# A change to a kernel

A Trainium2 kernel in raw Bass. Each change is traced through the code before it is run; then its result is given, and at the end why.

## The inputs

From the reference program:

~~~python
kernel_name = 'mk_hybrid_d1_jaxref_r8_1a0f43'
~~~

The reference program's inputs, by name, type and shape:

~~~text
L0_attn_a_x: float32 [2, 1024, 256]
L0_attn_a_Wq: float32 [256, 256]
L0_attn_a_Wk: float32 [256, 256]
L0_attn_a_Wv: float32 [256, 256]
L0_attn_a_Wo: float32 [256, 256]
L0_attn_b_attn_norm_w: float32 [256]
L0_attn_b_Wq: float32 [256, 256]
L0_attn_b_Wk: float32 [256, 256]
L0_attn_b_Wv: float32 [256, 256]
L0_attn_b_conv_q: float32 [256, 4]
L0_attn_b_conv_k: float32 [256, 4]
L0_attn_b_conv_v: float32 [256, 4]
L0_attn_b_Wbeta: float32 [32, 256]
L0_attn_b_out_norm_w: float32 [256]
L0_attn_b_Wout: float32 [256, 256]
L0_attn_b_mlp_norm_w: float32 [256]
L0_attn_b_Wgate: float32 [704, 256]
L0_attn_b_Wup: float32 [704, 256]
L0_attn_b_Wdown: float32 [256, 704]
L0_ffn_w_up_q: int32 [1024, 256]
L0_ffn_w_up_scale: float32 [1024, 4]
L0_ffn_b_up: float32 [1024]
L0_ffn_w_up_lora_a: float32 [256, 16]
L0_ffn_w_up_lora_b: float32 [16, 1024]
L0_ffn_w_down_q: int32 [256, 1024]
L0_ffn_w_down_scale: float32 [256, 16]
L0_ffn_b_down: float32 [256]
L0_ffn_w_down_lora_a: float32 [1024, 16]
L0_ffn_w_down_lora_b: float32 [16, 256]
~~~

## The kernel

This version passes the check below. Parts that the changes do not touch are left out, as marked.

~~~python
import concourse.bass as bass
from concourse import mybir
from contextlib import ExitStack
F32 = mybir.dt.float32
BF16 = mybir.dt.bfloat16
I32 = mybir.dt.int32
ACT = mybir.ActivationFunctionType
ALU = mybir.AluOpType
AX = mybir.AxisListType
B, T, D = 2, 1024, 256
H, DK = 32, 8
W = 128
NB = T // W
BT = B * W
KT = D // 128
HH = D // 128
HPH = H // HH
FF = 1024
FT = FF // 128
RANK = 16
QBLK = 64
INTER = 704
IT = (INTER + 127) // 128
TAPS = 4
C = 4
NC_ = W // C
VH = 2
VR = DK // VH
PAIRS_K = [(i, j) for i in range(1, C) for j in range(i)]
PAIRS_Q = [(i, j) for i in range(C) for j in range(i + 1)]
NPK, NPQ = len(PAIRS_K), len(PAIRS_Q)
PIECE_PAIRS = [(0, 0), (0, 1), (1, 0), (1, 1), (0, 2), (2, 0)]
SROWS = DK * len(PIECE_PAIRS)
MROW = SROWS
PADROW = SROWS + 3
BIG = 1e30
LOG_EXP_SET = "natural_log_exp_and_others"
LN_EPS, RMS_EPS, L2_MIN2 = 1e-5, 1e-6, 1e-24
HALF = FT // 2
# ... lines 40 to 47 stand in the diff
    with ExitStack() as ctx:
        def sb(name, shape, dt=F32):
            return ctx.enter_context(nc.sbuf_tensor(name, shape, dt))
        def sem(name):
            return ctx.enter_context(nc.semaphore(name))
        q_pieces = nc.dram_tensor("q_pieces", (NB, 3, HH, 128, B, W), BF16, kind="Internal").ap()
        k_pieces = nc.dram_tensor("k_pieces", (3, HH, 128, B, W + T), BF16, kind="Internal").ap()
        lane_q = nc.dram_tensor("lane_q", (B, HH, 128, W), F32, kind="Internal").ap()
        lane_k = nc.dram_tensor("lane_k", (B, HH, 128, W), F32, kind="Internal").ap()
        lane_v = nc.dram_tensor("lane_v", (B, HH, 128, W), F32, kind="Internal").ap()
        lane_o = nc.dram_tensor("lane_o", (B, HH, 128, W), F32, kind="Internal").ap()
        ident = sb("ident", [128, 128])
        ones = sb("ones", [128, 128])
        head_sum = sb("head_sum", [128, 128])
        to_lanes = sb("to_lanes", [128, B * HH, 128])
        edge_mask_f = sb("edge_mask_f", [128, 2 * SUB])
        tri_mask_f = sb("tri_mask_f", [128, 2 * W])
        identb = sb("identb", [128, 128], BF16)
        edge_mask = sb("edge_mask", [128, 2 * SUB], BF16)
        tri_mask = sb("tri_mask", [128, 2 * W], BF16)
        stack_cols = sb("stack_cols", [128, 2])
        eps = sb("eps", [128, 6])
        wqkv_a = sb("wqkv_a", [128, KT, 3 * D])
        wo_a = sb("wo_a", [128, KT, D])
        wqkv_b = sb("wqkv_b", [128, KT, 3 * D])
        wbeta = sb("wbeta", [128, KT, B, 128])
        wout_b = sb("wout_b", [128, KT, D])
        wgu = sb("wgu", [128, KT, 2 * INTER])
        wdown_b = sb("wdown_b", [128, IT, D])
        norm_w = sb("norm_w", [128, 3, KT])
        conv_w = sb("conv_w", [128, 3, HH, TAPS])
# ... lines 79 to 113 left out
        q_stack = sb("q_stack", [128, 2, HPH, W], BF16)
        k_stack = sb("k_stack", [128, 2, HPH, 2 * W], BF16)
        v_ext = sb("v_ext", [128, B, 2, H, VE])
        mx = sb("mx", [128, NG, HPH])
        nmx = sb("nmx", [128, NG, HPH])
        mpieces = sb("mpieces", [128, NG, 5, HPH], BF16)
        m_rows = sb("m_rows", [3 * HPH, 2, W], BF16)
        probs = sb("probs", [128, 3, 2 * 2 * W])
        o_rows = tok_c[:].rearrange("p b d -> p (b d)")
        rden = sb("rden", [128, HPH])
# ... lines 124 to 150 left out
        quant_in = sem("quant_in")
        lora_in = sem("lora_in")
        lora_prod = sem("lora_prod")
        lora_added = sem("lora_added")
        consts_cast = sem("consts_cast")
        weights_scaled = sem("weights_scaled")
        zeroed = sem("zeroed")
        pad_out = sem("pad_out")
        x_loaded = sem("x_loaded")
        x_used = sem("x_used")
        vstep = sem("vstep")
        astep = sem("astep")
        gstep = sem("gstep")
        x_again = sem("x_again")
        vars_next = sem("vars_next")
        rstd_next = sem("rstd_next")
        tok_next_ready = sem("tok_next_ready")
        turned_next = sem("turned_next")
        feat_next = sem("feat_next")
        v_kept = sem("v_kept")
        vars_ready = sem("vars_ready")
        rstd_ready = sem("rstd_ready")
        tok_ready = sem("tok_ready")
        turned = sem("turned")
        feat_ready = sem("feat_ready")
        qkv_done = sem("qkv_done")
        piece1 = sem("piece1")
        rest1 = sem("rest1")
        piece2 = sem("piece2")
        piece3 = sem("piece3")
# ... lines 181 to 186 stand in the diff
        max_done = sem("max_done")
        mpieces_ready = sem("mpieces_ready")
        m_turned = sem("m_turned")
        m_copied = sem("m_copied")
        m_in = [sem("m_in0"), sem("m_in1")]
        scores2 = sem("scores2")
        exp_done = sem("exp_done")
        pv_done = sem("pv_done")
        o_copied = sem("o_copied")
        o_turned = sem("o_turned")
        o_scaled = sem("o_scaled")
        wo_done = sem("wo_done")
        x1_ready = sem("x1_ready")
        x1b_ready = sem("x1b_ready")
        hid_done = sem("hid_done")
        hid_ready = sem("hid_ready")
        ffn_done = sem("ffn_done")
        x2_ready = sem("x2_ready")
        z_ready = sem("z_ready")
        projb_done = sem("projb_done")
        raw_ready = sem("raw_ready")
        beta_ready = sem("beta_ready")
        beta_exp = sem("beta_exp")
        conv_ready = sem("conv_ready")
        silu_ready = sem("silu_ready")
        sq_ready = sem("sq_ready")
        ss_done = sem("ss_done")
        rn_ready = sem("rn_ready")
        unit_ready = sem("unit_ready")
        prod_ready = sem("prod_ready")
# ... lines 217 to 222 left out
        held = sem("held")
        scanned = sem("scanned")
        terms_ready = sem("terms_ready")
        o_ready = sem("o_ready")
        o_out = sem("o_out")
        o_in = sem("o_in")
        osq_ready = sem("osq_ready")
        oss_done = sem("oss_done")
        ors_ready = sem("ors_ready")
        on_ready = sem("on_ready")
        wout_done = sem("wout_done")
        y_ready = sem("y_ready")
        xy_ready = sem("xy_ready")
        var_c_ready = sem("var_c_ready")
        rstd_c_ready = sem("rstd_c_ready")
        tok_c_ready = sem("tok_c_ready")
        turned_c = sem("turned_c")
        feat_c_ready = sem("feat_c_ready")
        gu_done = sem("gu_done")
        gate_ready = sem("gate_ready")
        act_ready = sem("act_ready")
        mlp_half = sem("mlp_half")
        mlp_done = sem("mlp_done")
        x3_ready = sem("x3_ready")
        x3b_ready = sem("x3b_ready")
        hid_c_done = sem("hid_c_done")
        hid_c_ready = sem("hid_c_ready")
        ffn_c_half = sem("ffn_c_half")
        ffn_c_done = sem("ffn_c_done")
        out_ready = sem("out_ready")
# ... lines 253 to 259 stand in the diff
            (wqkv_a[:], a["wqkv_a"].rearrange("(k p) n -> p k n", p=128)),
            (wo_a[:], a["wo_a"].rearrange("(k p) n -> p k n", p=128)),
            (b_up[:], a["b_up"]),
            (b_dn[:], a["b_dn"].broadcast_to([128, D])),
            (conv_w[:], a["conv_w"]),
            (wqkv_b[:], a["wqkv_b"].rearrange("(k p) n -> p k n", p=128)),
            (wbeta[:], a["wbeta"].rearrange("(k p) b n -> p k b n", p=128)),
            (norm_w[:], a["norm_w"]),
            (wout_b[:], a["wout_b"].rearrange("(k p) n -> p k n", p=128)),
            (wgu[:], a["wgu"].rearrange("(k p) n -> p k n", p=128)),
        ]
        consts = [(ident[:], a["ident"]), (ones[:], a["ones"]), (head_sum[:], a["head_sum"]),
                  (to_lanes[:], a["to_lanes"]), (edge_mask_f[:], a["edge_mask"]),
                  (tri_mask_f[:], a["tri_mask"]), (stack_cols[:], a["stack_cols"]), (eps[:], a["eps"])]
        q_up = k_stack[:, 0].rearrange("p a b -> p (a b)").bitcast(I32)
        q_dn = k_stack[:, 1].rearrange("p a b -> p (a b)").bitcast(I32)
        s_up = lane_buf[:, 0:KT * FF]
        s_dn = lane_buf[:, KT * FF:KT * FF + FT * D]
        lora_a_up = sqk[0:RANK, 0, 0:D]
        lora_b_dn = sqk[0:RANK, 0, D:2 * D]
        lora_b_up = hid[0:RANK, 0:4, :].rearrange("p a b -> p (a b)")
        lora_a_dn = hid[0:RANK, 4:8, :].rearrange("p a b -> p (a b)")
        block = ctx.enter_context(nc.Block())
        def terms_of(engine, cs, steps=range(C)):
            qc = q_l[:].rearrange("p k (c i) -> p i c k", i=C)
            n_c = cs.stop - cs.start
            for i in steps:
                for v in range(VR):
                    engine.tensor_tensor(out_terms[:, v, :, i, 0:DK], state[:, cs, v, :, C], qc[:, i, cs, :], ALU.mult)
                last = engine.tensor_tensor(
                    out_terms[:, :, :, i, DK:DK + C],
                    mm_[:, i, :, cs].rearrange("p j (o c) -> p o c j", o=1).broadcast_to([128, VR, n_c, C]),
# ... lines 292 to 294 left out
        def _(sp):
# ... lines 296 to 301 left out
            for half in range(128 // QBLK):
                rows = slice(half * QBLK, (half + 1) * QBLK)
                for k in range(KT):
                    sp.dma_start(s_up[rows, k * FF:(k + 1) * FF],
                                 a["s_up"][2 * k + half:2 * k + half + 1, :].broadcast_to([QBLK, FF])
                                 ).then_inc(quant_in, 16)
                for k in range(FT):
                    sp.dma_start(s_dn[rows, k * D:(k + 1) * D],
                                 a["s_dn"][2 * k + half:2 * k + half + 1, :].broadcast_to([QBLK, D])
                                 ).then_inc(quant_in, 16)
            for dst, src in [(lora_a_up, a["lora_a_up"]), (lora_b_dn, a["lora_b_dn"]),
                             (lora_b_up, a["lora_b_up"]), (lora_a_dn, a["lora_a_dn"])]:
                sp.dma_start(dst, src).then_inc(lora_in, 16)
            sp.wait_ge(zeroed, 1)
            for p in range(3):
                for hh in range(HH):
                    sp.dma_start(k_pieces[p, hh, :, :, 0:W],
                                 q_stack[:, 0, 0:B, :]).then_inc(pad_out, 16)
            sp.wait_ge(pad_out, 16 * 3 * HH)
            sp.wait_ge(stack_init, 2)
            def load_x(n, after_c):
                if after_c:
                    sp.wait_ge(held, n - 1)
                sp.dma_start(x_next[:], x_v[bass.ds(n, 1)].rearrange("n p b d -> (n p) b d")).then_inc(x_loaded, 16)
            def load_residual(n):
                sp.wait_ge(x_used, n + 1)
                sp.dma_start(x_in[:], x_v[bass.ds(n, 1)].rearrange("n p b d -> (n p) b d")).then_inc(x_again, 16)
            def load_stacks(n, g):
                b, hh = divmod(g, HH)
                for r, (i, j) in enumerate(PIECE_PAIRS):
                    rows = slice(r * DK, (r + 1) * DK)
                    sp.dma_start(q_stack[rows, g % 2], q_pieces[bass.ds(n, 1), i, hh, :, b, :].rearrange(
                        "n (h d) t -> d (n h) t", d=DK)).then_inc(stacks_in[g % 2], 16)
# ... lines 335 to 343 stand in the diff
                    sp.dma_start(q_pieces[bass.ds(n, 1), p].rearrange("n h p b t -> p (n h) b t"),
                                 pieces[:, 0, p, :].rearrange("p (h b t) -> p h b t", h=HH, b=B)
                                 ).then_inc(pieces_out, 16)
                    for hh in range(HH):
                        sp.dma_start(k_pieces[p, hh, :, :, bass.ds(n * W + W, W)],
                                     pieces[:, 1, p, hh * BT:(hh + 1) * BT].rearrange("p (b t) -> p b t", b=B)
                                     ).then_inc(pieces_out, 16)
            def load_max(n, g):
                sp.wait_ge(m_copied, n * NG + g + 1)
                for j in range(3):
                    sp.dma_start(q_stack[MROW + j:MROW + j + 1, g % 2], m_rows[j * HPH:(j + 1) * HPH, g % 2, :]
                                 ).then_inc(m_in[g % 2], 16)
            def outputs_out(n):
                sp.wait_ge(o_ready, n + 1)
                sp.dma_start(lane_o.rearrange("b hh (h v) t -> (b hh h) (v t)", v=VR),
                             o_l.rearrange("p v c i -> p (v c i)")).then_inc(o_out, 16)
            def outputs_in(n, front):
                sp.wait_ge(o_out, n * 16 + 16)
                for hh in range(HH):
                    if hh and front:
                        sp.wait_ge(pieces_out, n * 144 + 432)
                    sp.dma_start(o_t[:, hh], lane_o[:, hh].rearrange("b p t -> p b t")).then_inc(o_in, 16)
            def to_lanes_dma(n, after_c):
                sp.wait_ge(unit_ready, n * 2 + 2)
                sp.wait_ge(silu_ready, n * 3 + 3)
                for s, dst in enumerate((lane_q, lane_k, lane_v)):
                    for hh in range(HH):
                        sp.dma_start(dst[:, hh].rearrange("b p t -> p b t"),
                                     conv[:, s, hh * BT:(hh + 1) * BT].rearrange("p (b t) -> p b t", b=B)
                                     ).then_inc(lanes_out, 16)
                sp.wait_ge(lanes_out, n * 96 + 96)
                if after_c:
                    sp.wait_ge(wout_done, n)
                for src, dst in ((lane_q, q_l), (lane_k, k_l)):
                    sp.dma_start(dst[:].rearrange("p k t -> p (k t)"),
                                 src.rearrange("b hh (h o d) t -> (b hh h) o (d t)", o=1, d=DK)
                                 .broadcast_to([B * H, VH, DK * W])).then_inc(lanes_in, 16)
                sp.dma_start(v_l[:].rearrange("p k t -> p (k t)"),
                             lane_v.rearrange("b hh (h v) t -> (b hh h) (v t)", v=VR)).then_inc(lanes_in, 16)
            def body(t, scan=True, following=True, front=True):
                n = t + 1
                if front:
                    load_x(t + 2, scan)
                if following:
                    for g in range(2):
                        load_max(n, g)
                    for g in range(2, NG):
                        sp.wait_ge(scores2, n * N_UNITS + (g - 1) * UPG)
                        load_stacks(n, g)
                    load_max(n, 2)
                if front:
                    pieces_to_dram(t + 2)
                if following:
                    load_max(n, 3)
                if scan:
                    outputs_out(t)
                    outputs_in(t, front)
                if front:
                    if not scan:
                        sp.wait_ge(pieces_out, (t + 2) * 144 + 144)
# ... lines 404 to 409 stand in the diff
                if scan:
                    sp.wait_ge(out_ready, t + 1)
                    sp.dma_start(out_v[bass.ds(t, 1)].rearrange("n p b d -> (n p) b d"), z_c[:]
                                 ).then_inc(out_stored, 16)
            load_x(0, False)
            load_residual(0)
            pieces_to_dram(0)
# ... lines 417 to 422 stand in the diff
            body(NB - 2, front=False)
            body(NB - 1, following=False, front=False)
            sp.wait_ge(out_stored, 16 * NB + 16)
        @block.gpsimd
        def _(pool):
            pool.memset(q_stack[:], 0.0).then_inc(zeroed, 1)
            pool.memset(v_ext[:], 0.0).then_inc(gstep, 1)
            pool.wait_ge(gstep, 1)
            pool.memset(v_ext[:, :, :, :, DK:DK + 1], 1.0).then_inc(zeroed, 1)
            pool.memset(raw[:], 0.0).then_inc(zeroed, 1)
            pool.memset(mpieces[:], 0.0).then_inc(zeroed, 1)
            pool.memset(tm[:], 0.0).then_inc(zeroed, 1)
            pool.memset(mm_[:], 0.0).then_inc(zeroed, 1)
            pool.memset(state[:], 0.0).then_inc(zeroed, 1)
            pool.sem_clear(gstep)
            steps = 0
            def done(ins):
                nonlocal steps
                steps += 1
                ins.then_inc(gstep, 1)
                pool.wait_ge(gstep, steps)
            def first_terms(n):
                pool.wait_ge(scanned, n + 1)
                terms_of(pool, slice(0, NC_ // 2)).then_inc(terms_ready, 1)
            def ffn_bias(n):
                pool.wait_ge(x1_ready, n + 1)
                pool.wait_ge(tok_ready, n * 3 + 2)
                for b in range(B):
                    last = pool.tensor_tensor(x1[:, b], x1[:, b], b_dn[:], ALU.add)
                last.then_inc(x1b_ready, 1)
# ... lines 453 to 460 left out
            def til(n):
# ... lines 462 to 464 left out
                for j in range(C):
                    for i in range(j, C):
                        dst = first[:, :, :, i, DK] if j == 0 else tmp_v[:, :, :, i]
                        last = pool.tensor_tensor(dst, tm[:, :, i, j:j + 1].broadcast_to([128, NC_, VR]),
# ... lines 469 to 475 left out
            def body(t, scan=True, following=True):
                nonlocal steps
                steps = 0
                if scan:
# ... lines 480 to 482 left out
                if scan:
# ... lines 484 to 488 left out
            body(-1, scan=False)
# ... lines 490 to 494 left out
        def _(act):
# ... lines 496 to 534 left out
                    act.copy(pieces[:, s, 0], bank[6 + s][:]).then_inc(piece1, 1)
            def piece_second(n):
                for s in range(2):
                    act.wait_ge(rest1, n * 2 + s + 1)
                    act.copy(pieces[:, s, 1], rest[:, s]).then_inc(piece2, 1)
            def values_keep(n):
                act.wait_ge(qkv_done, n * 3 + 3)
                act.copy(v_next[:].rearrange("p b d -> p (b d)"), bank[2][:]).then_inc(v_kept, 1)
            def values_out(n):
                act.wait_ge(v_kept, n + 1)
                for b in range(B):
                    last = act.copy(v_ext[:, b, 1, :, 0:DK], v_next[:, b].rearrange("p (h d) -> p h d", d=DK))
                last.then_inc(v_done, 1)
            def max_rows(n, g):
                act.wait_ge(m_turned, n * NG + g + 1)
                act.copy(m_rows[:, g % 2], bank_b[0:3 * HPH, 0:W]).then_inc(m_copied, 1)
            def exp_of(n, g, v):
                u = g * UPG + v
                act.wait_ge(scores2, n * N_UNITS + u + 1)
                act.activation(probs[:, u % 3], score_bank[u % 3][:], ACT.Exp,
                               scale=float(DK) ** -0.5).then_inc(exp_done, 1)
            def out_rows(n, g):
                act.wait_ge(pv_done, n * NG + g + 1)
                if g:
                    act.wait_ge(o_turned, n * NG + g)
                act.copy(o_rows, bank[5][:]).then_inc(o_copied, 1)
            def attention(n, after_c, front):
                for pair in range(NG // 2):
                    g = 2 * pair
                    if pair and front:
                        piece_second(n + 1)
# ... lines 566 to 574 stand in the diff
                        exp_of(n, g + 1, v)
                    out_rows(n, g + 1)
                    if pair == 0 and front:
                        turn_next(n + 1)
                        piece_first(n + 1, after_c)
                        values_keep(n + 1)
                done(act.copy(v_ext[:, :, 0, :, 0:DK], v_ext[:, :, 1, :, 0:DK]))
                if front:
                    values_out(n + 1)
                turn_a(n, 1)
            def ffn_start(n):
                norm_a(n, 1)
                turn_a(n, 2)
            def ffn(n, lo, hi):
                for i in range(lo, hi):
                    act.wait_ge(hid_done, n * FT + i + 1)
                    act.activation(hid[:, i, :], bank[1 + i % 2][:, 0:BT], ACT.Relu,
                                   bias=b_up[:, i:i + 1]).then_inc(hid_ready, 1)
            def norms_z(n):
                norm_a(n, 2)
                act.wait_ge(z_ready, n + 1)
                for b in range(B):
                    done(act.activation(sq[:], z[:, b], ACT.Square, accum_out=lnv[:, b:b + 1]))
                rsqrt(rstd[:], lnv[:], lnt[:], 1, 1.0 / D).then_inc(sq_rstd, 1)
            def beta_exp_of(n):
                act.wait_ge(projb_done, n * 4 + 1)
                act.activation(beta_l[:], bank[4][:, 0:W], ACT.Exp, scale=-1.0).then_inc(beta_exp, 1)
            def raw_of(n, s):
                act.wait_ge(projb_done, n * 4 + s + 2)
                for hh in range(HH):
# ... lines 605 to 650 left out
            def body(t, scan=True, following=True, front=True):
# ... lines 652 to 654 left out
                if scan:
                    hold(t)
                if following:
                    attention(n, scan, front)
                    ffn_start(n)
                    ffn(n, 0, 2)
                if scan:
# ... lines 662 to 664 left out
                if scan:
# ... lines 666 to 668 left out
                if scan:
# ... lines 670 to 677 left out
                if scan:
# ... lines 679 to 682 left out
                if scan:
# ... lines 684 to 686 left out
                if scan:
# ... lines 688 to 690 left out
                if scan:
                    gate_of(t, 4)
                if following:
                    silu_twice(n, 2)
                if scan:
                    gate_of(t, 5)
                nc.scalar.preload_act_table_set(LOG_EXP_SET)
                if following:
                    l2_norms(n)
                if scan:
                    norm_c(t)
                if following:
                    pairs_out(n)
                if scan:
                    turn_c(t, 2)
                    ffn_c(t, 0, FT)
                act.sem_clear(astep)
            act.wait_ge(consts_in, 16 * len(consts))
            act.wait_ge(weights_in, 16 * (len(plain) + IT))
            nc.scalar.preload_act_table_set(LOG_EXP_SET)
            norm_next(0)
            turn_next(0)
            piece_first(0, False)
            values_keep(0)
            values_out(0)
            piece_second(0)
            act.sem_clear(astep)
            body(-1, scan=False)
            with act.Fori(0, NB - 2) as t:
                body(t)
            body(NB - 2, front=False)
# ... lines 722 to 730 stand in the diff
            dve.wait_ge(consts_in, 16 * len(consts))
            dve.tensor_copy(identb[:], ident[:])
            dve.tensor_copy(edge_mask[:], edge_mask_f[:])
            dve.tensor_copy(tri_mask[:], tri_mask_f[:]).then_inc(consts_cast, 1)
            dve.wait_ge(quant_in, 16 * (2 + 2 * (KT + FT)))
            dve.scalar_tensor_tensor(out=w_up[:].rearrange("p k n -> p (k n)"), in0=q_up, scalar=-7.5,
                                     in1=s_up, op0=ALU.add, op1=ALU.mult)
            dve.scalar_tensor_tensor(out=w_dn[:].rearrange("p k n -> p (k n)"), in0=q_dn, scalar=-7.5,
                                     in1=s_dn, op0=ALU.add, op1=ALU.mult).then_inc(vstep, 1)
            dve.wait_ge(vstep, 1)
            dve.wait_ge(lora_prod, 1)
            for k in range(KT):
                for c in range(2):
                    w = w_up[:, k, c * 512:(c + 1) * 512]
                    dve.tensor_tensor(w, w, bank[2 * k + c][:], ALU.add)
            for k in range(FT // 2):
                w = w_dn[:, 2 * k:2 * k + 2, :].rearrange("p a n -> p (a n)")
                dve.tensor_tensor(w, w, bank[4 + k][:], ALU.add).then_inc(lora_added, 1)
            dve.wait_ge(weights_in, 16 * (len(plain) + IT))
            for k in range(KT):
                for w, i in ((wqkv_b[:, k], 0), (wbeta[:, k], 0), (wout_b[:, k], 1), (wgu[:, k], 2)):
                    last = dve.tensor_scalar(w, w, norm_w[:, i, k:k + 1], None, ALU.mult)
            last.then_inc(weights_scaled, 1)
            dve.wait_ge(zeroed, 7)
            dve.wait_ge(pad_out, 16 * 3 * HH)
            dve.tensor_scalar(q_stack[:], q_stack[:], stack_cols[:, 0:1], None, ALU.add).then_inc(stack_init, 1)
            dve.memset(k_stack[:], 0.0).then_inc(vstep, 1)
            dve.wait_ge(vstep, 2)
            dve.tensor_scalar(k_stack[:], k_stack[:], stack_cols[:, 1:2], None, ALU.add).then_inc(stack_init, 1)
            dve.sem_clear(vstep)
# ... lines 761 to 801 left out
            def max_unit(n, u):
                g, v = divmod(u, UPG)
                dve.wait_ge(scores1, n * N_UNITS + u + 1)
                dve.tensor_reduce(mx[:, g, 2 * v:2 * v + 2],
                                  bank[1 + u % 2][:, 0:2 * SPAN].rearrange("p (h k) -> p h k", h=2),
                                  AX.X, ALU.max).then_inc(max_done, 1)
            def max_piece(n, g, step, before):
                nm = nmx[:, g]
                if step == 0:
                    dve.wait_ge(max_done, n * N_UNITS + (g + 1) * UPG)
                    return mark(dve.tensor_scalar(nm, mx[:, g], -1.0, None, ALU.mult))
                dve.wait_ge(vstep, before)
                if step == 1:
                    return mark(dve.tensor_copy(mpieces[:, g, 0], nm))
                if step == 2:
                    return mark(dve.tensor_tensor(nm, nm, mpieces[:, g, 0], ALU.subtract))
                if step == 3:
                    return mark(dve.tensor_copy(mpieces[:, g, 1], nm))
                dve.tensor_tensor(mpieces[:, g, 2], nm, mpieces[:, g, 1], ALU.subtract).then_inc(mpieces_ready, 1)
                return None
            def out_scale(n, g):
# ... lines 823 to 826 left out
                dve.tensor_tensor(
                    tok[:, b, hh * 128:(hh + 1) * 128].rearrange("p (h d) -> p h d", d=DK), ov[:, :, 0:DK],
                    rden[:].rearrange("p (h o) -> p h o", o=1).broadcast_to([128, HPH, DK]),
# ... lines 830 to 836 left out
            def second_residual(n, after_c, front):
                dve.wait_ge(ffn_done, n + 1)
                dve.wait_ge(x1b_ready, n + 1)
                if after_c:
# ... lines 841 to 874 left out
            def units(n):
# ... lines 876 to 878 left out
            def products(n, hh):
# ... lines 880 to 883 left out
                at = 0
                for left, lo in ((kk, 1), (qq, 0)):
                    for i in range(lo, C):
                        m = i if lo else i + 1
                        for b in range(B):
                            last = dve.tensor_tensor(prodk[:, hh, b, at:at + m, :], kk[:, b, 0:m],
                                                     left[:, b, i:i + 1].broadcast_to([128, m, NC_]), ALU.mult)
                        at += m
                last.then_inc(prod_ready, 1)
            def inverse_head(n):
# ... lines 894 to 896 left out
                for i in range(C):
                    dve.tensor_scalar(tm[:, :, i, i], bc[:, :, i], -1.0, None, ALU.mult)
                for at, (i, j) in enumerate(PAIRS_K):
                    dve.scalar_tensor_tensor(out=pair_l[:, at, :], in0=pair_l[:, at, :], scalar=-1.0,
                                             in1=bc[:, :, i], op0=ALU.mult, op1=ALU.mult)
                for at, (i, j) in enumerate(PAIRS_Q):
                    dve.tensor_copy(mm_[:, i, j, :], pair_l[:, NPK + at, :])
                done(dve.tensor_copy(state[:, 0, :, :, C], state[:, NC_, :, :, C]))
            def inverse_rows(n):
                for i in range(1, C):
                    for j in reversed(range(i)):
                        at = PAIRS_K.index((i, j))
                        g = pair_l[:, at, :].rearrange("p (c o) -> p c o", o=1).broadcast_to([128, NC_, j + 1])
                        row = tm[:, :, i, 0:j + 1]
                        if j == i - 1:
                            done(dve.tensor_tensor(row, g, tm[:, :, j, 0:j + 1], ALU.mult))
                        else:
                            done(dve.tensor_tensor(tmp_t[:, :, 0:j + 1], g, tm[:, :, j, 0:j + 1], ALU.mult))
                            done(dve.tensor_tensor(row, row, tmp_t[:, :, 0:j + 1], ALU.add))
                dve.nop().then_inc(tm_ready, 1)
            def til_keys(n):
                dve.wait_ge(lanes_in, n * 48 + 48)
                kc = k_l[:].rearrange("p k (c i) -> p c i k", i=C)
                for j in range(C):
                    for i in range(j, C):
                        last = dve.tensor_tensor(
                            (k_til if j == 0 else tmp_k)[:, :, i, :],
                            tm[:, :, i, j:j + 1].broadcast_to([128, NC_, DK]), kc[:, :, j, :], ALU.mult)
                    done(last)
                    if j:
# ... lines 927 to 937 stand in the diff
                    out_scale(n, 1)
                if front and at == NEXT_AT[0]:
                    norm_next_vars(n + 1)
                if front and at == NEXT_AT[1]:
                    norm_next_apply(n + 1)
                if front and at == REST_AT:
                    rests_first(n + 1)
                if front and at == REST2_AT:
                    rests_second(n + 1)
                return before
            def scan(n, lo, hi, following, front):
                kc = k_l[:].rearrange("p k (c i) -> p c k i", i=C)
                if lo == 0:
                    dve.wait_ge(til_ready, n + 1)
                other = None
                for c in range(lo, hi):
                    at = mark(dve.tensor_tensor(
                        first[:, c, :, :, 0:DK],
                        state[:, c, :, :, C].rearrange("p v (o k) -> p v o k", o=1).broadcast_to([128, VR, C, DK]),
                        k_til[:, c:c + 1].broadcast_to([128, VR, C, DK]), ALU.mult))
                    if following:
                        other = between(n + 1, 4 * c, other, front)
                    dve.wait_ge(vstep, at)
                    at = mark(dve.tensor_reduce(u_l[:, c], first[:, c], AX.X, ALU.add))
                    if following:
                        other = between(n + 1, 4 * c + 1, other, front)
                    dve.wait_ge(vstep, at)
                    at = mark(dve.tensor_tensor(
                        state[:, c, :, :, 0:C],
                        u_l[:, c].rearrange("p v (o i) -> p v o i", o=1).broadcast_to([128, VR, DK, C]),
                        kc[:, c:c + 1].broadcast_to([128, VR, DK, C]), ALU.mult))
                    if following:
                        other = between(n + 1, 4 * c + 2, other, front)
                    dve.wait_ge(vstep, at)
                    at = mark(dve.tensor_reduce(state[:, c + 1, :, :, C], state[:, c], AX.X, ALU.add))
                    if following:
                        other = between(n + 1, 4 * c + 3, other, front)
                    dve.wait_ge(vstep, at)
# ... lines 976 to 981 left out
            def behind_scan(n, has_scan, following, front, other):
                at = 4 * NC_
                def next_part(count):
                    nonlocal at, other
                    for _ in range(count):
                        if following:
                            other = between(n + 1, at, other, front)
                        at += 1
                next_part(LAST_AT + 1 - at)
# ... lines 991 to 1040 left out
            def body(t, has_scan=True, following=True, front=True):
# ... lines 1042 to 1044 left out
                other = scan(t, AHEAD, NC_, following, front) if has_scan else None
                if following and not has_scan:
                    for at in range(4 * NC_):
                        other = between(n, at, other, front)
# ... lines 1049 to 1074 left out
                if following:
                    units(n)
# ... lines 1077 to 1087 left out
                if following:
# ... lines 1089 to 1091 left out
                    scan(n, 0, AHEAD, False, False)
# ... lines 1093 to 1106 left out
        def _(pe):
# ... lines 1108 to 1122 left out
            def turn(src, dst_bank):
                for k in range(KT):
                    for b in range(B):
                        at = (k * B + b) * W
                        last = pe.transpose(dst_bank[:, at:at + W], src[:, b, k * 128:(k + 1) * 128], ident[:])
# ... lines 1128 to 1165 left out
            def scores_max(n, g, lo, hi):
                if lo == 0:
                    pe.wait_ge(stacks_in[g % 2], (n * (NG // 2) + g // 2 + 1) * 16 * STACK_DMAS)
                for v in range(lo, hi):
                    u = g * UPG + v
                    if u >= 2:
                        pe.wait_ge(max_done, n * N_UNITS + u - 1)
                    pb = bank[1 + u % 2][:, 0:2 * SPAN]
                    edges = pb.rearrange("p (h k) -> p h k", h=2)
                    for e in range(2):
                        pe.matmul(edges[:, :, e * W:e * W + SUB], identb[:],
                                  edge_mask[:, e * SUB:(e + 1) * SUB].rearrange("p (o s) -> p o s", o=1)
                                  .broadcast_to([128, 2, SUB]), start=(e == 0), stop=False, skip_group_check=True)
                    for hp in range(2):
                        for s in range(W // SUB):
                            last = pe.matmul(pb[s * SUB:(s + 1) * SUB, hp * SPAN:(hp + 1) * SPAN],
                                             q_stack[:, g % 2, 2 * v + hp, s * SUB:(s + 1) * SUB],
                                             k_stack[:, g % 2, 2 * v + hp, s * SUB:s * SUB + SPAN],
                                             start=False, stop=True, skip_group_check=True)
                    last.then_inc(scores1, 1)
            def turn_max(n, g):
                pe.wait_ge(mpieces_ready, n * NG + g + 1)
                if g % 2:
                    pe.wait_ge(m_copied, n * NG + g)
                elif g:
                    pe.wait_ge(o_scaled, n * NG + g)
                pe.transpose(bank_b[0:5 * HPH, 0:W], mpieces[:, g].rearrange("p j h -> p (j h)"),
                             identb[:]).then_inc(m_turned, 1)
            def scores(n, u):
                g, v = divmod(u, UPG)
                if v == 0:
                    pe.wait_ge(m_in[g % 2], (n * (NG // 2) + g // 2 + 1) * 48)
                if u >= 3:
                    pe.wait_ge(exp_done, n * N_UNITS + u - 2)
                pb = score_bank[u % 3]
                pe.matmul(pb[:], identb[:], tri_mask[:].rearrange("p (o t) -> p o t", o=1)
                          .broadcast_to([128, 2, 2 * W]), start=True, stop=False, skip_group_check=True)
                for hp in range(2):
                    for kb in range(2):
                        at = (hp * 2 + kb) * W
                        last = pe.matmul(pb[:, at:at + W], k_stack[:, g % 2, 2 * v + hp, kb * W:(kb + 1) * W],
                                         q_stack[:, g % 2, 2 * v + hp, :], start=False, stop=True,
                                         skip_group_check=True)
                last.then_inc(scores2, 1)
            def values(n, u):
                g, v = divmod(u, UPG)
                pe.wait_ge(exp_done, n * N_UNITS + u + 1)
                if v == 0 and g:
                    pe.wait_ge(o_copied, n * NG + g)
                for hp in range(2):
                    b, h = divmod(2 * u + hp, H)
                    row, col = 32 * (h % 4), (h % HPH) // 4 * W
                    for kb in range(2):
                        last = pe.matmul(bank[5][row:row + VE, col:col + W], v_ext[:, b, kb, h, :],
                                         probs[:, u % 3, (hp * 2 + kb) * W:(hp * 2 + kb + 1) * W],
                                         start=(kb == 0), stop=(kb == 1))
                if v == UPG - 1:
                    last.then_inc(pv_done, 1)
            def turn_out(n, g):
                pe.wait_ge(o_copied, n * NG + g + 1)
                if g % 2 == 0:
                    pe.wait_ge(m_copied, n * NG + g + 2)
                else:
                    pe.wait_ge(o_scaled, n * NG + g)
                for j in range(4):
                    last = pe.transpose(bank[0][:, j * W:(j + 1) * W], o_rows[:, j * W:(j + 1) * W], ident[:])
                last.then_inc(o_turned, 1)
# ... lines 1233 to 1238 stand in the diff
                    scores_max(n, g + 1, 0, MAX_TURN_AT)
                    turn_max(n, g)
                    scores_max(n, g + 1, MAX_TURN_AT, UPG)
                    if pair == 0:
                        pe.wait_ge(v_done, n + 1)
                        if after_c:
                            pe.wait_ge(out_stored, n * 16)
                    u0, u1 = 2 * pair * UPG, (2 * pair + 2) * UPG
# ... lines 1247 to 1258 stand in the diff
                        if u == u0 + UPG + 5 and pair == 0 and front:
                            turn_next(n + 1)
                    if pair == 0 and front:
                        queries_keys(n + 1)
                    turn_out(n, g + 1)
                    if pair == 0 and front:
                        values_in(n + 1)
                turn_a(n, 1)
                to_tokens(bank[1], f, wo_a, [(k, 128) for k in range(KT)]).then_inc(wo_done, 1)
            def ffn_up(n, lo, hi):
                if lo == 0:
                    turn_a(n, 2)
                    pe.wait_ge(x1_ready, n + 1)
                for i in range(lo, hi):
                    if i >= 2:
                        pe.wait_ge(hid_ready, n * FT + i - 1)
                    for k in range(KT):
                        last = pe.matmul(bank[1 + i % 2][:, 0:BT], w_up[:, k, i * 128:(i + 1) * 128],
                                         f[:, k], start=(k == 0), stop=(k == KT - 1))
                    last.then_inc(hid_done, 1)
            def ffn_down(n):
                pe.wait_ge(hid_ready, n * FT + FT)
                to_tokens(bank[3], hid, w_dn, [(k, 128) for k in range(FT)]).then_inc(ffn_done, 1)
            def beta_in(n):
                for b in range(B):
                    for k in range(KT):
                        last = pe.matmul(bank[4][:, 0:W], wbeta[:, k, b, :], feat[:, k, b, :],
                                         start=(b == 0 and k == 0), stop=(b == B - 1 and k == KT - 1))
                last.then_inc(projb_done, 1)
            def delta_in(n):
# ... lines 1289 to 1356 left out
            def body(t, scan=True, following=True, front=True):
                n = t + 1
                if following:
                    attention(n, scan, front)
                    ffn_up(n, 0, HALF)
                if scan:
# ... lines 1363 to 1365 left out
                if scan:
# ... lines 1367 to 1369 left out
                if scan:
# ... lines 1371 to 1377 left out
                if scan:
# ... lines 1379 to 1382 left out
                if scan:
# ... lines 1384 to 1387 left out
                if scan:
# ... lines 1389 to 1396 left out
            body(-1, scan=False)
# ... lines 1398 to 1401 left out
def kernel(**inputs):
# ... lines 1403 to 1434 left out
    lanes = np.zeros((128, B * HH, B * HH, HPH, VH), np.float32)
    for s in range(B * HH):
        lanes[:, s, s] = (p[:, None] // DK == np.arange(HPH)[None])[:, :, None]
# ... lines 1438 to 1443 left out
    cols[PADROW, 0] = 1
# ... lines 1445 to 1449 left out
    ar["pad_row"] = pad
    ar["zero_rows"] = np.zeros((3, HPH, W), ml_dtypes.bfloat16)
# ... lines 1452 to 1461 left out
~~~

## The check

Each version is built for the chip and then run in the instruction-level simulator with its race detector on. The run must end, and the outputs must be finite and agree with the reference within bounds. A version can fail by a data race, a semaphore race, a deadlock, NaN or inf, wrong values, a read of memory that it has not written, or a refusal by the build. The simulator fills memory that was never written with NaN and refuses most reads of bytes that still belong to an earlier tile.

## Change 1, to the kernel above

~~~diff
--- before.py
+++ after.py
@@ -40,8 +40,7 @@
 SUB = 32
 SPAN = W + SUB
 VE = 16
-MAX_TURN_AT = 4
-TURN_AT = 2
+MAX_TURN_AT = 5
 UPG = HPH // 2
 NG = B * HH
 def layer_program(nc, a):
@@ -181,6 +180,7 @@
         v_done = sem("v_done")
         pieces_out = sem("pieces_out")
         stacks_in = [sem("stacks_in0"), sem("stacks_in1")]
+        pad_in = sem("pad_in")
         stack_init = sem("stack_init")
         sq_rstd = sem("sq_rstd")
         scores1 = sem("scores1")
@@ -253,7 +253,7 @@
         out_stored = sem("out_stored")
         inner = [(i, min(128, INTER - 128 * i)) for i in range(IT)]
         N_UNITS = B * H // 2
-        STACK_DMAS = 2 * len(PIECE_PAIRS) + 2
+        STACK_DMAS = 2 * len(PIECE_PAIRS) + 1
         x_v = a["x"].rearrange("b (n p) d -> n p b d", p=W)
         out_v = a["out"].rearrange("b (n p) d -> n p b d", p=W)
         plain = [
@@ -335,9 +335,11 @@
                     sp.dma_start(k_stack[rows, g % 2], k_pieces[j, hh, :, b, bass.ds(n * W, 2 * W)].rearrange(
                         "(h d) t -> d h t", d=DK)).then_inc(stacks_in[g % 2], 16)
                 sp.dma_start(q_stack[MROW:MROW + 3, g % 2], a["zero_rows"]).then_inc(stacks_in[g % 2], 16)
-                sp.dma_start(k_stack[PADROW:PADROW + 1, g % 2],
-                             a["pad_row"][:, bass.ds(n * W, 2 * W)].rearrange("a (o t) -> a o t", o=1)
-                             .broadcast_to([1, HPH, 2 * W])).then_inc(stacks_in[g % 2], 16)
+            def load_pad(n):
+                for ring in range(2):
+                    sp.dma_start(k_stack[PADROW:PADROW + 1, ring],
+                                 a["pad_row"][:, n * W:(n + 2) * W].rearrange("a (o t) -> a o t", o=1)
+                                 .broadcast_to([1, HPH, 2 * W])).then_inc(pad_in, 16)
             def pieces_to_dram(n):
                 sp.wait_ge(piece3, n * 2 + 2)
                 for p in range(3):
@@ -404,6 +406,8 @@
                     for g in range(2):
                         sp.wait_ge(scores2, n * N_UNITS + (g + 3) * UPG)
                         load_stacks(t + 2, g)
+                    if not scan:
+                        load_pad(1)
                     load_residual(t + 2)
                 if following:
                     to_lanes_dma(n, scan)
@@ -417,6 +421,7 @@
             sp.wait_ge(pieces_out, 144)
             for g in range(2):
                 load_stacks(0, g)
+            load_pad(0)
             body(-1, scan=False)
             with sp.Fori(0, NB - 2) as t:
                 body(t)
@@ -566,9 +571,9 @@
                     max_rows(n, g)
                     for v in range(UPG):
                         exp_of(n, g, v)
-                        if v == TURN_AT:
+                        if v == 0:
                             max_rows(n, g + 1)
-                        if v == TURN_AT and pair == 0 and front:
+                        if v == 2 and pair == 0 and front:
                             norm_next(n + 1)
                     out_rows(n, g)
                     for v in range(UPG):
@@ -722,9 +727,10 @@
             body(NB - 1, following=False, front=False)
         AHEAD = 4
         AHEAD = 4
-        MAX_AT = [16 + k for k in range(2 * UPG)] + [96 + k for k in range(2 * UPG)]
-        PIECES_AT = [(0, 24, 1), (1, 32, 1), (2, 104, 1), (3, 112, 1)]
-        OUT_AT, NEXT_AT, REST_AT, REST2_AT = (66, 86), (37, 48), 91, 103
+        AHEAD = 4
+        MAX_AT = [16 + k // 2 for k in range(2 * UPG)] + [96 + k // 2 for k in range(2 * UPG)]
+        PIECES_AT = [(0, 20), (1, 24), (2, 100), (3, 104)]
+        OUT_AT, NEXT_AT, REST_AT, REST2_AT = (56, 80), (29, 40), 86, 92
         LAST_AT = 4 * NC_
         @block.vector
         def _(dve):
@@ -927,11 +933,14 @@
                         done(dve.tensor_tensor(k_til[:, :, j:C, :], k_til[:, :, j:C, :],
                                                tmp_k[:, :, j:C, :], ALU.add))
             def between(n, at, before, front):
-                for g, start, stride in PIECES_AT:
-                    if at in range(start, start + 5 * stride, stride):
-                        before = max_piece(n, g, (at - start) // stride, before)
-                if at in MAX_AT:
-                    max_unit(n, MAX_AT.index(at))
+                units = [u for u in range(N_UNITS) if MAX_AT[u] == at]
+                for k in range(2):
+                    for g, start in PIECES_AT:
+                        step = 2 * (at - start) + k
+                        if 0 <= step < 5:
+                            before = max_piece(n, g, step, before)
+                    if k < len(units):
+                        max_unit(n, units[k])
                 if at == OUT_AT[0]:
                     out_scale(n, 0)
                 if at == OUT_AT[1]:
@@ -1233,6 +1242,8 @@
             def attention(n, after_c, front):
                 for pair in range(NG // 2):
                     g = 2 * pair
+                    if pair == 0:
+                        pe.wait_ge(pad_in, 64 if after_c else 32)
                     if pair and front:
                         pe.wait_ge(v_kept, n + 2)
                     scores_max(n, g, 0, UPG)
@@ -1247,12 +1258,11 @@
                     if pair and front:
                         pe.wait_ge(rest1, n * 2 + 4)
                     scores(n, u0)
+                    turn_max(n, g + 1)
                     scores(n, u0 + 1)
                     for u in range(u0 + 1, u1 + 1):
                         if u + 1 < u1:
                             scores(n, u + 1)
-                        if u == u0 + TURN_AT:
-                            turn_max(n, g + 1)
                         values(n, u - 1)
                         if u == u0 + UPG + 2:
                             turn_out(n, g)
~~~

### Trace

1. Hunks in order.
 - Constants: `MAX_TURN_AT` goes from 4 to 5 and `TURN_AT` is removed.
 - A new semaphore `pad_in`.
 - `STACK_DMAS` goes from 14 to 13.
 - The pad DMA leaves `load_stacks` and becomes `load_pad(n)`, which writes `k_stack[51, ring]` for both rings.
 - SP calls `load_pad(1)` in `body` when `not scan`, and `load_pad(0)` before `body(-1)`.
 - ACT: `max_rows(n, g + 1)` moves to `v == 0`; `norm_next` stays at `v == 2`.
 - DVE: new `MAX_AT`, `PIECES_AT`, `OUT_AT`, `NEXT_AT`, `REST_AT`, `REST2_AT`, and a reworked `between`.
 - PE: a wait on `pad_in`, and `turn_max(n, g + 1)` moves between `scores(n, u0)` and `scores(n, u0 + 1)`.

2. Sizes: HPH=16, UPG=8, NG=4, N_UNITS=32, NC_=32, NB=8. `PIECE_PAIRS` has 6 entries, so `load_stacks` issues 12 piece DMAs plus one `zero_rows` DMA, 13 in all. `STACK_DMAS = 2 * len(PIECE_PAIRS) + 1` is 13. PE waits `(n*2 + g//2 + 1) * 16 * 13`, the full sum per ring. The count agrees.

3. Do removed names survive? The printed uses of `TURN_AT` were two on ACT and one on PE, and all three are replaced. The local `units` inside `between` shadows the function `units(n)` only in that scope; `body` still calls the outer one. No name fault appears.

4. First pad load: does anything still write `k_stack` partition 51? DVE adds `stack_cols[:, 1:2]` with `stack_init`, and SP executed `sp.wait_ge(stack_init, 2)` before loading stacks. `load_stacks` writes rows 0..47 of `k_stack`; row 51 is disjoint. PE waits for 32, which is two DMAs of 16, the full increments. The Trainium skill says only the full count means all data landed, and 32 can be met by nothing else: the next two pad DMAs are issued only after `scores2` reaches 32, long after PE passed that wait. Closed.

5. Second pad load: can it overwrite row 51 while block 0 is read? In `body(-1)`, SP waits `scores2 >= 24` and then `scores2 >= 32` before `load_pad(1)`. Ring 0's last reader is group 2 (units 16..23) and ring 1's is group 3 (units 24..31). `scores_max` for those groups precedes their `scores` on PE, where matmuls complete in order. The write is ordered after all reads. Block 1 has `after_c` true and waits for 64 before `scores_max(n, 0, ...)`, covering both rings. In later trips 64 is already met and nothing increments further.

6. Are blocks 2 to 7 right with the pad of block 1? They formerly loaded `pad_row[:, n*W:(n+2)*W]`; now they keep columns W..3W. This holds if the pad is constant from column W on. The lines that build `pad` are left out. The printed geometry supports it: `k_pieces` has W+T columns, only `0:W` filled from the zeroed stack as prehistory, and real keys start at `n * W + W`. Block 0 alone sees the prehistory. No printed line contradicts it.

7. `MAX_AT` by hand: units 0..15 sit at 16,16,17,17,...,23,23; units 16..31 at 96,...,103. There are 32 entries, so `MAX_AT[u]` is in range. Scan starts at chunk 4, thus `at`=16, and the first pair is not skipped. The no-scan loop covers 0..127; the largest used position is 106. The call with 128 in `behind_scan` matches nothing.

8. Pieces: group 0 starts at 20. At 20: step 0, unit 8, step 1, unit 9. At 21: step 2, unit 10, step 3, unit 11. At 22: step 4, unit 12, then unit 13. Step 0 waits `max_done >= 8`, and units 0..7 were issued at 16..19. Group 1 starts at 24, after unit 15 at 23; groups 2 and 3 start at 100 and 104, after units 23 and 31. Could two groups share `before`? Group 0 ends at 22 and returns None; group 1 begins with step 0, which ignores `before`. Steps 1 to 4 each wait `vstep` for the previous mark, so the read-after-write through `nm` is guarded, as the Trainium skill requires on DVE.

9. Does interleaving deadlock with PE? Before `mpieces_ready` for group 0, DVE must finish units 8..11, needing `scores1` of 12. PE issues `scores_max(n, 1, 0, 5)`, units 8..12, before `turn_max(n, 0)`. Unit 12 waits `max_done >= 11`, met by unit 10. With 5 units the requirement is covered with one to spare. The same holds in pair 1: units 24..28 against DVE needing up to 27.

10. The moved `turn_max(n, 1)`: PE runs `scores(0)`, which waits `m_in[0]`, from `load_max(n, 0)`, from `m_copied` 1, from ACT `max_rows(n, 0)`, from `turn_max(n, 0)`. Then `turn_max(n, 1)` waits `mpieces_ready` 2 (DVE at 26) and `m_copied` 1. ACT does `exp_of` unit 0 after `scores(0)`, then `max_rows(n, 1)` after this transpose, then `exp_of` unit 1. `scores(1)` follows the transpose. No cycle arises, and DVE up to 26 needs no ACT attention result. Pair 1: `scores(16)` waits `exp_done` 14, already issued, then `turn_max(n, 3)` waits DVE at 106.

11. `bank_b` sharing: `turn_max(n, 1)` overwrites only after `m_copied` 1; `turn_out(n, 0)` waits `m_copied` 2; `turn_max(n, 2)` waits `o_scaled` 2. Row slots: `m_rows[:, 1]` is rewritten by `max_rows(n, 3)` after PE's `scores(8)` waited for `load_max(n, 1)` on `m_in[1]`. The early `load_max(n, 1)` write to `q_stack` ring 1 follows `turn_max(n, 1)`, which follows every `scores_max` of group 1. Ordered.

12. Other moved DVE points: vars at 29, then ACT `norm_next` (after unit 2), then apply at 40, then PE `turn_next` at unit step 13. `out_scale` 0 at 56 needs `turn_out(n, 0)` at step 10, which needs only results from DVE 29 and earlier. `out_scale` 1 at 80 needs `turn_out(n, 1)`, which waits `o_scaled` 1 from 56. First rest at 86 needs `piece1`, produced at the end of pair 0. Second rest at 92 needs `piece2`; ACT issues `piece_second` before `max_rows(n, 2)`, so it does not wait for DVE 96 on. SP's `pieces_to_dram` comes after `load_max(n, 2)`, reached from DVE 102. Order is acyclic, though some bodies of these helpers are left out.

13. Weighing: no printed fault survives. The riskiest new access is the one-time write of `k_stack` row 51 by `load_pad(1)`, closed by `sp.wait_ge(scores2, n * N_UNITS + (g + 3) * UPG)` and PE's wait for 64. The remaining doubt is the unseen `pad` values and the helpers. The forecast is a pass.

Verdict before the run: it passes the check (chance of passing: 88 in 100).

### Result

The version passed the check.

## Why change 1 passed

A near version deadlocked:

~~~text
DeadlockException: Deadlock detected!
simulate(): machine quiescent with 64 timeline(s) still parked — deadlock:
  core 0 I-139: parked on SemWait { wait: SyncWait { sync_type: semaphore, id: 143, ant_name: Some("m_copied"), wait_mode: sem_ge_imm, wait_value: Some(1), wait_reg: None }, receive_overhead_ns: 0 }
  core 0 I-1836: parked on SemWait { wait: SyncWait { sync_type: semaphore, id: 139, ant_name: Some("scores1"), wait_mode: sem_ge_imm, wait_value: Some(15), wait_reg: None }, receive_overhead_ns: 7 }
[cut]
~~~

From that version to this one:

~~~diff
--- before.py
+++ after.py
@@ -41,5 +41,5 @@
 SPAN = W + SUB
 VE = 16
-MAX_TURN_AT = 6
+MAX_TURN_AT = 5
 UPG = HPH // 2
 NG = B * HH
@@ -934,10 +934,12 @@
                                                tmp_k[:, :, j:C, :], ALU.add))
             def between(n, at, before, front):
-                for g, start in PIECES_AT:
-                    if start <= at < start + 5:
-                        before = max_piece(n, g, at - start, before)
-                for u in range(N_UNITS):
-                    if MAX_AT[u] == at:
-                        max_unit(n, u)
+                units = [u for u in range(N_UNITS) if MAX_AT[u] == at]
+                for k in range(2):
+                    for g, start in PIECES_AT:
+                        step = 2 * (at - start) + k
+                        if 0 <= step < 5:
+                            before = max_piece(n, g, step, before)
+                    if k < len(units):
+                        max_unit(n, units[k])
                 if at == OUT_AT[0]:
                     out_scale(n, 0)
~~~

The place most likely to break is the handshake in pair 0: PE stops in `turn_max(n, 0)` until DVE has completed the last negated-maximum piece, while DVE is also taking `max_unit` for the next group. The rule comes from the code: PE must have issued every unit that DVE takes before that last piece.

Here `step = 2 * (at - start) + k` puts group 0's step 4 at 22, ahead of unit 12. DVE then needs `scores1` at 12. With `MAX_TURN_AT = 5`, PE issues units 8 to 12 first, so `scores1` reaches 13. Pair 1 repeats this with units 24 to 28 against a need up to 27.

The near version took one step per position, so step 4 fell at 24, after units 14 and 15 at 23. With `MAX_TURN_AT = 6`, PE had issued only units 0 to 13, 14 increments, before waiting on `mpieces_ready`. Unit 14 waits `scores1 >= 15`, exactly the wait of I-1836, likely on DVE. I-139 is likely SP in `load_max(0, 0)`, waiting `m_copied >= 1`, which follows the blocked transpose. By the same count, 5 with the old `between` would also stop (not run); the reworked loop decides the case.

On a chip. No chip run of this version is shown, and a pass in the simulator leaves that open.

The trace in hindsight. The forecast was right. Step 9 decided it, on the order laid out in step 8: DVE needs units 8 to 11 and PE issues 8 to 12. Step 13 named `load_pad(1)` as the riskiest access; the near run shows that the handshake of step 9 was the tighter place.

Step 6 rested on pad values that are left out. Step 10's claim about DVE up to 26 and step 12's helper bodies rested partly on left-out lines, as did the `bank_b` sharing of step 11. The pass settles these doubts for the simulator and this check only.

To carry over. When one engine's interleaved schedule and another's issue split are both moved, count the units the first must take before it signals, and check that the second issues at least that many before it waits for the signal.
